# A change to a kernel

A Trainium2 kernel in raw Bass. Each change is traced through the code before it is run; then its result is given, and at the end why.

## The inputs

From the reference program:

~~~python
kernel_name = 'mk_gnn_resnorm_d2_gnn_r32_e9f945'
~~~

The reference program's inputs, by name, type and shape:

~~~text
x: float32 [3125, 128]
src: int32 [100000]
dst: int32 [100000]
edge_attr_16: float32 [100000, 16]
edge_weight: float32 [100000]
node_vec1: float32 [3125, 1]
L0_gnn_w_enc: float32 [128, 128]
L0_gnn_b_enc: float32 [128]
L0_gnn_g_enc: float32 [128]
L0_gnn_be_enc: float32 [128]
L0_gnn_w_time: float32 [32, 1]
L0_gnn_b_time: float32 [32]
L0_gnn_g_time: float32 [32]
L0_gnn_be_time: float32 [32]
L0_gnn_wm: float32 [2, 160, 320]
L0_gnn_bm: float32 [2, 160]
L0_gnn_gm: float32 [2, 160]
L0_gnn_bem: float32 [2, 160]
L0_gnn_wu: float32 [2, 160, 320]
L0_gnn_bu: float32 [2, 160]
L0_gnn_gu: float32 [2, 160]
L0_gnn_beu: float32 [2, 160]
L0_gnn_wg: float32 [2, 1, 160]
L0_gnn_bg: float32 [2, 1]
L0_gnn_w_out: float32 [128, 160]
L0_gnn_b_out: float32 [128]
L1_gnn_Wl: float32 [3, 128, 128]
L1_gnn_bl: float32 [3, 128]
L1_gnn_Wr: float32 [3, 128, 128]
L1_gnn_br: float32 [3, 128]
L1_gnn_We: float32 [3, 16, 128]
L1_gnn_att_w: float32 [3, 4, 32]
L1_gnn_bias: float32 [3, 128]
L1_gnn_gamma: float32 [3, 128]
L1_gnn_beta: float32 [3, 128]
L1_gnn_Wf: float32 [128, 128]
L1_gnn_bf: float32 [128]
~~~

## The kernel

This version passes the check below. Parts that the changes do not touch are left out, as marked.

~~~python
from contextlib import ExitStack
import concourse.bass as bass
from concourse import mybir
F32 = mybir.dt.float32
BF16 = mybir.dt.bfloat16
I32 = mybir.dt.int32
ALU = mybir.AluOpType
ACT = mybir.ActivationFunctionType
AX = mybir.AxisListType
N = 3125
E = 100000
B = 112
NB = 28
# ... lines 14 to 17 left out
T = 812
NQ = T // 4
NG = (NQ + 1) // 2
NCH = (NQ + 7) // 8
# ... lines 22 to 24 left out
D = 160
BIG = -float(2 ** 100)
# ... lines 27 to 33 left out
AREA = 51800
# ... lines 35 to 40 left out
TILES = [0]
# ... lines 42 to 48 left out
    def wait_ge(self, sem, value):
        if value > self.seen.get(sem.name, 0):
            self.eng.wait_ge(sem, value)
            self.seen[sem.name] = value
    def wait_own(self):
        self.wait_ge(*self.last)
    def done(self, inst, sem=None):
        sem = sem or self.own
        inst.then_inc(sem, 1)
        self.count[sem.name] = self.count.get(sem.name, 0) + 1
        self.last = (sem, self.count[sem.name])
        return self.last
def gnn_program(nc, a, out):
    with ExitStack() as ctx:
# ... lines 63 to 73 left out
        ident = sb("ident", [128, 128])
        identb = sb("identb", [128, 128], BF16)
        iota = sb("iota", [128, B])
        ones = sb("ones", [128, 128])
        rmask = sb("rmask", [B, 1])
        padc = sb("padc", [B, 1])
        eps = sb("eps", [128, 1])
        mone = sb("mone", [128, 1])
        AR = sb("AR", [128, AREA])
        PS = [ctx.enter_context(nc.psum_tensor(f"PS{i}", [128, 512], F32)) for i in range(8)]
        cur = [0]
        def carve(n, parts=128):
            r = AR[0:parts, cur[0]:cur[0] + n]
            cur[0] += n
            assert cur[0] <= AREA, cur[0]
            return r
# ... lines 90 to 97 left out
        STE = carve(4 * 1024).rearrange("p (g n) -> p g n", g=4)
# ... lines 99 to 104 left out
        nbeB = carve(D)
# ... lines 106 to 118 left out
        att2B = nbeB[:, 0:128]
        WLx = WPQ1[:, 0:132]
        WEx = WPQ1[0:16, D:D + 132]
        ssq33, tw33, n33 = (carve(NB, B) for _ in range(3))
        mud = carve(2)
# ... lines 124 to 138 stand in the diff
        K4 = carve(128)
        KTC = carve(128)
        cur[0] = u0
        RL = carve(2 * 512).rearrange("p (g n) -> p g n", g=2)
        AB = carve(2 * 528).rearrange("p (g k h c) -> p g k h c", g=2, k=4, h=4)
        PX = carve(3 * 528).rearrange("p (g k h c) -> p g k h c", g=3, k=4, h=4)
        AL = carve(2 * 128).rearrange("p (g h t) -> p g h t", g=2, h=4)
# ... lines 146 to 152 stand in the diff
        NW, FD, FR = carve(4, 1), carve(4, 1), carve(4, 1)
        assert cur[0] <= AREA - 4 * T - TK - NB, cur[0]
# ... lines 155 to 160 stand in the diff
        CR = carve(NB, B)
        one_row = ones[0:1, 0:B]
        k = [0]
        def tmp(n, parts=128):
            r = AR[0:parts, k[0]:k[0] + n]
# ... lines 166 to 199 left out
        RANK = AR[:, e0 + 2 * T + 256:e0 + 2 * T + 320]
# ... lines 201 to 213 left out
        TABQ = tab_flat.rearrange("p (b f) -> p b f", f=D)
# ... lines 215 to 221 left out
        WU1v = WU1.rearrange("p (k f) -> p k f", k=2)
        WU2v = WU2.rearrange("p (k f) -> p k f", k=2)
# ... lines 224 to 231 stand in the diff
        WO1 = WPQ1[:, 0:128]
        WO2 = WPQ2[:, 0:128]
        H2 = AR[0:B, NB * 128:NB * 128 + NB * 128].rearrange("p (b f) -> p b f", f=128)
# ... lines 235 to 237 left out
        LK, LD, CM, SM, AM = (AR[0:1, zs + i * TK:zs + (i + 1) * TK] for i in range(5))
# ... lines 239 to 268 left out
        s_dve, s_act, s_pe = sem("s_dve"), sem("s_act"), sem("s_pe")
        s_tp, s_ts, s_mm, s_aev, s_dev = (sem(n) for n in ("s_tp", "s_ts", "s_mm", "s_aev", "s_dev"))
        s_sum, s_rms, s_sw, s_vt, s_scat, s_acc = (
            sem(n) for n in ("s_sum", "s_rms", "s_sw", "s_vt", "s_scat", "s_acc"))
        s_oh, s_ea, s_turn, s_ste_ev, s_nbx = (sem(n) for n in ("s_oh", "s_ea", "s_turn", "s_ste_ev", "s_nbx"))
# ... lines 274 to 277 left out
        s_e, s_relu, s_att, s_lin = (sem(n) for n in ("s_e", "s_relu", "s_att", "s_lin"))
        s_at, s_s0, s_v, s_car, s_c, s_arg, s_pt, s_f, s_pb, s_r = (
            sem(n) for n in ("s_at", "s_s0", "s_v", "s_car", "s_c", "s_arg", "s_pt", "s_f", "s_pb", "s_r"))
        s_p, s_px, s_oh2, s_scat2, s_acc2, s_rs = (sem(n) for n in ("s_p", "s_px", "s_oh2", "s_scat2", "s_acc2", "s_rs"))
# ... lines 282 to 286 left out
        DV = places("eps identb padea keys neg dl hs cnt sb ge bt ht1 tinit xinit wenc sumsq0 sumsq1 henc "
                    "w0 wu0 src tw0 edge0 m0_0 m0_1 m0_2 m0_3 us0_0 h0_0 us0_1 h0_1 us0_2 h0_2 us0_3 h0_3 "
                    "w1 wu1 edge1 m1_0 m1_1 m1_2 m1_3 us1_0 h1_0 us1_1 h1_1 us1_2 h1_2 us1_3 h1_3 "
                    "on0 x0_0 x0_1 on1 x1_0 x1_1 on2 x2_0 x2_1 on3 x3_0 x3_1 "
                    "ga0 init0 pad0 gedge0 ga1 sum0 var0 hc0_0 hc0_1 hc0_2 hc0_3 "
                    "init1 pad1 gedge1 ga2 sum1 var1 hc1_0 hc1_1 hc1_2 hc1_3 "
# ... lines 293 to 309 left out
        def dev_at(p, b, s=0):
            per = DE.count(p)
            return NB * DE.index(p) + b * per + s + 1 if b >= 0 else 0
        def quad_at(layer, j):
            return layer * NQ + j + 1 if j >= 0 else 0
        def pair_at(layer, u):
            return layer * 2 * NQ + u + 1 if u >= 0 else 0
        def tile_at(layer, t):
            return layer * T + t + 1 if t >= 0 else 0
        def gath_sem(layer, t):
            g = layer * T + t
            return s_g[g % 32], 16 * (g // 32 + 1)
        def ste_slot(layer, t):
            return ((layer - 1) * NG + t // 8) % 4 if layer >= 1 else (t // 8) % 4
        def ste_sem(layer, t):
            g = (layer - 1) * NG + t // 8
            return s_ste[g % 4], 16 * (g // 4 + 1)
        def nb_slot(layer, i):
            return (layer * NG + i // 2) % 4 * 2 + i % 2
        def nl_sem(layer, i):
# ... lines 330 to 333 left out
        def chunk_end(c):
            return min(8 * c + 8, NQ)
        def chunk_at(layer, c):
            return layer * NCH + c + 1 if c >= 0 else 0
        def step_of(j, lag):
            c = (j - lag - 8) // 8
            return c if (j - lag) % 8 == 0 and 0 <= c < NCH else None
# ... lines 341 to 345 left out
        def block_of(cache, name, t):
            g = t // 8
            if cache.get("g") != g:
                _, vs = nc.values_load_multi_w_load_instructions(
                    BT[0:1, g * 8:g * 8 + half(g)], engines=[ENG[name]], min_val=0, max_val=NB,
                    skip_runtime_bounds_check_because="a sum of NB comparisons, so 0 to NB")
                cache["g"], cache["v"] = g, vs
            return cache["v"][t % 8]
        def gpsimd_program(e):
# ... lines 355 to 407 left out
            for layer in range(5):
                if layer < 2:
                    w.wait_ge(s_tab, 16 * (layer + 1))
                    w.wait_ge(s_dve, DV["src"])
                else:
                    w.wait_ge(s_tab, 32 + 32 * (layer - 1))
                for t in range(T):
                    off = bass.IndirectOffsetOnAxis(ap=SRC[:, t:t + 1], axis=0)
# ... lines 416 to 429 stand in the diff
            w = Turn(e, s_o)
            def load(i, dst, src):
# ... lines 432 to 473 left out
            for l in range(2):
# ... lines 475 to 483 left out
                w.wait_ge(s_aev, aev_at(f"tab{l}", NB - 1))
# ... lines 485 to 499 left out
                if l == 0:
# ... lines 501 to 503 left out
                    for g8 in range(NG + 3):
                        if g8 < NG:
                            if g8 == 0:
                                w.wait_ge(s_dve, DV["tw0"])
                            w.wait_ge(s_ea, 2 * g8 - 6)
                            e.dma_start(RG[:, g8 % 4, 0:half(g8), :].rearrange("p t w -> p (t w)"),
                                        recv[:, g8 * 8 * RW:(g8 * 8 + half(g8)) * RW]).then_inc(s_rg[g8 % 4], 16)
                        o8 = g8 - 3
                        if o8 >= 0:
                            w.wait_ge(s_ste_ev, min(2 * o8 + 2, NQ))
                            e.dma_start(ste_d[o8][:, 0:half(o8) * 128], STE[:, o8 % 4, 0:half(o8) * 128]).then_inc(s_st[o8 % 4], 16)
                else:
                    w.wait_ge(s_tab, 32)
                    e.dma_start(LK, KEY[127:128, :]).then_inc(s_lk, 16)
                    e.dma_start(LD[:, 0:T], DL[127:128, :]).then_inc(s_lk, 16)
                    for g8 in range(NG + 8):
                        if g8 < NG:
                            read_ste(e, w, 1, g8)
                        if 2 <= g8 < NG + 2:
                            o8 = g8 - 2
                            w.wait_ge(s_nbx, min(2 * o8 + 2, NQ))
                            n0, hb = 2 * o8 % 8, half(o8) // 4
                            e.dma_start(nbb_d[o8][:, 0:hb * 4 * B], NBB[:, n0:n0 + hb, :, :].rearrange("p g k n -> p (g k n)")).then_inc(
                                s_nb[o8 % 4], 16)
                        if g8 >= 6 and g8 % 4 == 2 and (g8 - 6) // 4 < NCH:
# ... lines 529 to 531 left out
                            e.dma_start(mrow_d[c].unsqueeze(0), MRS[:, c % 2, :]).then_inc(s_ms[c % 2], 16)
# ... lines 533 to 538 left out
            for l in range(3):
# ... lines 540 to 551 left out
                load(i + 1, biB, bc(a["bias"][l], B))
                w.wait_ge(s_dve, DV[f"ga{l}"])
# ... lines 554 to 560 stand in the diff
                        for k4 in range(4):
# ... lines 562 to 570 stand in the diff
                        elif l > 0:
                            w.wait_ge(s_oh2, quad_at(l - 1, NQ - 1))
                        n0, hb = nb_slot(l, 2 * o8), half(o8) // 4
                        e.dma_start(NBB[:, n0:n0 + hb, :, :].rearrange("p g k n -> p (g k n)"), nbb_d[o8][:, 0:hb * 4 * B]).then_inc(
                            nl_sem(l, 2 * o8)[0], 16)
# ... lines 576 to 582 left out
        def mask_slot(l, c):
            return (l * NCH + c) % 2
        def mask_sem(l, c):
            return s_ml[mask_slot(l, c)], 32 * ((l * NCH + c) // 2 + 1)
        def load_masks(e, w, l, c):
            k = l * NCH + c
            if k >= 2:
                w.wait_ge(s_arg, k - 1)
                w.wait_ge(s_r, k - 1)
            e.dma_start(MK[:, k % 2, :], mask_d[c]).then_inc(s_ml[k % 2], 16)
            e.dma_start(MR[:, k % 2, :], mrow_d[c].unsqueeze(0)).then_inc(s_ml[k % 2], 16)
        def read_ste(e, w, layer, g8):
# ... lines 595 to 605 stand in the diff
                w.wait_ge(s_e, pair_at(layer - 2, 2 * (2 * (g8 - 4) + 1) + 1))
            e.dma_start(STE[:, ste_slot(layer, 8 * g8), 0:half(g8) * 128], ste_d[g8][:, 0:half(g8) * 128]).then_inc(
                ste_sem(layer, 8 * g8)[0], 16)
        def scalar_program(e):
# ... lines 610 to 625 left out
            for i in range(28):
                e.dma_start(recv[:, i * (T // 28) * RW:(i + 1) * (T // 28) * RW], PADT).then_inc(s_ld[3], 16)
# ... lines 628 to 642 left out
            def ranks(g):
                w.wait_ge(s_gm, g + 1)
                w.wait_ge(s_rk, g)
                for n in range(TILES[g], TILES[g + 1]):
                    kk = n - TILES[g]
                    w.wait_ge(s_row, (n - 64) // 16 + 1)
                    x = e.activation(junk[:, kk, :], PS[4 + g % 2][:, kk * 128:(kk + 1) * 128], ACT.Relu, bias=mone[:, 0:1],
                                     accum_out=RANK[:, n % 64:n % 64 + 1])
# ... lines 651 to 670 left out
            def root(x, scale, name):
                w.wait_ge(s_dve, DV[name])
                w.wait_ge(s_dve, DV["eps"])
# ... lines 674 to 679 left out
            for l in range(2):
                for b in range(-1, NB):
                    if b + 1 < NB:
                        turn_block(f"tab{l}", b + 1, 0, (b + 1) % 2, HT1, HT2, True)
                    if b >= 0:
                        w.wait_ge(s_mm, mm_at(f"tab{l}", b))
                        w.wait_ge(s_dve, DV["henc"] if l == 0 else DV[f"h0_{b // CH}"])
                        done(e.activation(Z[:, b, 0:D], PS[2 + b % 4][0:B, 0:D], ACT.Copy), s_aev)
                for j in range(-2, NQ):
                    if l == 0 and j + 2 < NQ:
# ... lines 690 to 692 left out
                        done(e.activation(SQB[:, i % 6, :, B:128],
                                          RG[:, (i // 2) % 4, (i % 2) * 4:(i % 2) * 4 + 4, 3:19], ACT.Copy), s_ea)
                    if l == 0 and 0 <= j + 1 < NQ:
                        i, g8 = j + 1, (j + 1) // 2
# ... lines 697 to 703 stand in the diff
                        w.wait_ge(s_oh, quad_at(l, i))
                        w.wait_ge(s_dve, DV["tw0"])
                        if i >= 4:
                            w.wait_ge(s_scat, pair_at(l, 2 * (i - 4) + 1))
                        for kk in range(4):
                            t = 4 * i + kk
                            x = e.activation(SW[:, i % 4, kk, :], SQB[:, i % 6, kk, 0:B], ACT.Copy, scale=W[:, t:t + 1])
                        done(x, s_sw)
                        if l > 0:
                            g8 = i // 2
                            if g8 >= 4:
                                w.wait_ge(s_nb[g8 % 4], 16 * (g8 // 4))
                            done(e.activation(NBB[:, i % 8, :, :], SQB[:, i % 6, :, 0:B], ACT.Copy), s_nbx)
                    if l == 1 and j >= 0 and j % 8 == 0:
                        c = j // 8
# ... lines 719 to 735 stand in the diff
                        turn_block(f"upd{l}", b + 1, 1, 2 + (b + 1) % 2, MT1, MT2, True)
                    if b < 0:
                        continue
                    w.wait_ge(s_mm, mm_at(f"upd{l}", b))
                    w.wait_ge(s_dve, DV[f"m{l}_{b // CH}"])
                    done(e.activation(U[:, b, :], PS[4 + b % 4][0:B, 0:161], ACT.Copy), s_aev)
# ... lines 742 to 747 left out
            for b in range(-1, NB):
# ... lines 749 to 754 left out
                done(e.activation(Z128[:, b, :], PS[2 + b % 4][0:B, 0:128], ACT.Copy), s_aev)
                if b % CH == CH - 1:
                    q, lo = b // CH, b + 1 - CH
                    w.wait_ge(s_dve, DV[f"on{q}"])
                    done(e.activation(n33[:, lo:lo + CH], n33[:, lo:lo + CH], ACT.Sqrt), s_act)
                    done(root(ssq33[:, lo:lo + CH], 1.0 / 128, f"x{q}_0"), s_act)
            for l in range(3):
# ... lines 762 to 802 stand in the diff
                w.wait_ge(s_pe, PM[f"var{l}"])
                done(e.activation(RL[0:B, 0, 0:128], PS[0][0:B, 0:128], ACT.Sqrt, bias=eps[0:B, :], scale=1.0 / N), s_act)
            for b in range(-1, NB):
                if b + 1 < NB:
                    turn_block("fin", b + 1, 0, (b + 1) % 2, HT1, HT2, False)
                if b < 0:
                    continue
# ... lines 810 to 815 left out
        def tensor_program(e):
# ... lines 817 to 855 left out
            def look_up(g):
                w.wait_ge(s_cb, g + 1)
                for n in range(TILES[g], TILES[g + 1]):
                    kk = n - TILES[g]
# ... lines 860 to 894 left out
            w.wait_ge(s_pool, PL["ident"])
            w.wait_ge(s_w[0], 16 * 11)
            for b in range(-1, NB):
# ... lines 898 to 904 left out
                w.wait_ge(s_dev, dev_at("enc", b - 2))
# ... lines 906 to 908 left out
            for l in range(2):
                p = f"tab{l}"
                for b in range(-1, NB):
# ... lines 912 to 920 left out
                    w.wait_ge(s_dev, dev_at(p, b - 4))
                    e.matmul(PS[bk][0:B, 0:320], HT1[:, b % 3, :], WPQ1, start=True, stop=False)
                    done(e.matmul(PS[bk][0:B, 0:320], HT2[:, b % 3, :], WPQ2, start=False, stop=True), s_mm)
                cp = {}
                for j in range(-2, NQ + 2):
                    if l == 0 and 0 <= j + 1 < NQ:
# ... lines 927 to 929 left out
                        w.wait_ge(s_ste_ev, i - 1)
                        for kk in range(4):
                            x = e.transpose(PS[6 + i % 2][:, kk * 128:(kk + 1) * 128], SQB[:, i % 6, kk, :], ident[:, :])
                        done(x, s_turn)
                    if l == 1 and j >= 1 and j % 8 == 1:
                        c = j // 8
# ... lines 936 to 967 stand in the diff
                        turn_block(p, b + 1, 0, H, (b + 1) % 2, True)
                        w.wait_ge(s_dve, DV[f"m{l}_{(b + 1) // CH}"])
                        turn_block(p, b + 1, 1, Z, 2 + (b + 1) % 2, True)
                    if b < 0:
                        continue
# ... lines 973 to 992 left out
            for l in range(3):
                p = f"gat{l}"
                hsrc = X if l == 0 else H2
                for b in range(-1, NB):
# ... lines 997 to 1004 left out
                    w.wait_ge(s_dev, dev_at(p, b - 2, 1))
                    e.matmul(PS[2 + b % 2][0:B, 0:132], HT1[:, b % 3, :], WLx, start=True, stop=True)
                    done(e.matmul(PS[4 + b % 2][0:B, 0:132], HT1[:, b % 3, :], WRx, start=True, stop=True), s_mm)
                cp = {}
                def scat(i):
                    w.wait_ge(s_px, quad_at(l, i))
                    w.wait_ge(s_oh2, quad_at(l, i))
# ... lines 1012 to 1063 stand in the diff
                w.wait_ge(s_dve, DV[f"sum{l}"])
                done(e.matmul(PS[0][0:B, 0:128], ones[0:B, 0:B], RL[0:B, 0, 0:128], start=True, stop=True), s_pe)
                w.wait_ge(s_dve, DV[f"var{l}"])
                done(e.matmul(PS[0][0:B, 0:128], ones[0:B, 0:B], RL[0:B, 0, 0:128], start=True, stop=True), s_pe)
# ... lines 1068 to 1079 left out
        def vector_program(e):
            w = Turn(e, s_vown)
            done = w.done
            def v(inst):
                w.done(inst)
# ... lines 1085 to 1104 left out
            w.wait_ge(s_pool, PL["ident"])
# ... lines 1106 to 1269 left out
            for l in range(2):
# ... lines 1271 to 1289 left out
                for b in range(NB):
                    w.wait_ge(s_aev, aev_at(f"tab{l}", b))
# ... lines 1292 to 1331 left out
                def onehot(i):
                    if i >= 6:
                        w.wait_ge(s_sw, quad_at(l, i - 6))
# ... lines 1335 to 1359 left out
                def chunk_masks(c):
# ... lines 1361 to 1363 left out
                    kt, o, r, t0 = KTC, MKS[:, c % 2, :], MRS[:, c % 2, :], 32 * c
# ... lines 1365 to 1380 left out
                    done(e.tensor_scalar(o[:, 1:128], o[:, 1:128], BIG, None, ALU.mult), s_mk)
                for j in range(-2, NQ + 2):
                    if j + 2 < NQ:
                        onehot(j + 2)
                    if l == 1 and j == 0:
                        w.wait_ge(s_tab, 32)
# ... lines 1387 to 1408 stand in the diff
                                    w.wait_ge(*acc_done)
# ... lines 1410 to 1415 stand in the diff
                    Ab = ACC1[:, lo:lo + CH, :]
                    w.wait_own()
                    m = e.tensor_tensor(M, Ab[:, :, D:161].to_broadcast([B, CH, D]), over(nbeB[0:B, :]), ALU.mult)
# ... lines 1419 to 1482 left out
            for l in range(3):
# ... lines 1484 to 1497 left out
                def scans(c):
                    mk = MK[:, mask_slot(l, c), :]
# ... lines 1500 to 1518 stand in the diff
                    v(e.tensor_tensor_scan(GE_[:, ::-1], r[:, 511:383:-1], BE_[:, ::-1], BIG, ALU.add, ALU.max))
                    w.wait_own()
                    v(e.tensor_tensor_scan(GL_, r[:, 128:256], BL_, BIG, ALU.add, ALU.max))
                    w.wait_own()
                    v(e.scalar_tensor_tensor(vn[:, :, 0], g4[:, :, 31], r[:, 737:738], vr[:, :, 32], ALU.add, ALU.max))
                    v(e.tensor_tensor(NW, v0.rearrange("p (h t) -> p h t", h=4)[:, :, 0], g4[:, :, 0], ALU.max))
# ... lines 1525 to 1529 left out
                    done(e.tensor_tensor(FD, vr[:, :, 0], NW, ALU.subtract), s_car)
                def args(c):
# ... lines 1532 to 1548 stand in the diff
                            skip_runtime_bounds_check_because="a sum of NB comparisons, so 0 to NB")
# ... lines 1550 to 1556 stand in the diff
                            w.wait_ge(*acc_done_[0])
                            o = ACC2[:, bass.ds(block_of(cs, "vector", t), 1), :, :]
                            x = e.tensor_tensor(o, o, PS[6 + v_ % 2][0:B, (t % 2) * 132:(t % 2 + 1) * 132].rearrange(
# ... lines 1560 to 1578 stand in the diff
                            w.wait_ge(s_lin, quad_at(l, j - 2))
                        done(e.tensor_tensor(
                            AB[:, j % 2, :, :, 0:32], RL[:, j % 2, :].rearrange("p (k h c) -> p k h c", k=4, h=4),
                            attB.unsqueeze(1).to_broadcast([128, 4, 128]).rearrange("p k (h c) -> p k h c", h=4), ALU.mult), s_att)
                        w.wait_ge(s_att, quad_at(l, j))
                        c = j // 8
                        if c >= 2:
                            w.wait_ge(s_at, chunk_at(l, c - 2))
                        done(e.tensor_reduce(AL[:, c % 2, :, 4 * j % 32:4 * j % 32 + 4].rearrange("p h t -> p t h"),
                                             AB[:, j % 2, :, :, :], AX.X, ALU.add), s_lin)
                w.wait_ge(s_acc2, pair_at(l, 2 * NQ - 1))
# ... lines 1590 to 1680 left out
~~~

## The check

Each version is built for the chip and then run in the instruction-level simulator with its race detector on. The run must end, and the outputs must be finite and agree with the reference within bounds. A version can fail by a data race, a semaphore race, a deadlock, NaN or inf, wrong values, a read of memory that it has not written, or a refusal by the build. The simulator fills memory that was never written with NaN and refuses most reads of bytes that still belong to an earlier tile.

## Change 1, to the kernel above

~~~diff
--- before.py
+++ after.py
@@ -124,15 +124,18 @@
         GC = carve(2)
         SGN = beB_[:, :]
         ring0 = cur[0]
+        xq0 = cur[0]
         XJ = carve(32 * D)
         SQB = carve(6 * 512).rearrange("p (g k n) -> p g k n", g=6, k=4)
         NBB = carve(16 * B).bitcast(BF16).rearrange("p (g k n) -> p g k n", g=8, k=4)
+        XQ = AR[:, xq0:xq0 + 12 * 528]
+        SQ4 = AR[:, xq0 + 6400:xq0 + 8192].rearrange("p (g k n) -> p g k n", g=4, k=4)
         u0 = cur[0]
         RG = carve(4 * 8 * RW).rearrange("p (g t w) -> p g t w", g=4, w=RW)
         SW = carve(4 * 4 * B).rearrange("p (g k n) -> p g k n", g=4, k=4)
-        VB = carve(3 * 644).rearrange("p (g k n) -> p g k n", g=3, k=4)
+        VB = carve(6 * 322).rearrange("p (g k n) -> p g k n", g=6, k=2)
         JK = carve(D)
-        SSQ = carve(4 * 8).rearrange("p (g n) -> p g n", g=4)
+        SSQ = carve(8 * 4).rearrange("p (g n) -> p g n", g=8)
         MKS = carve(2 * 193).bitcast(BF16).rearrange("p (g n) -> p g n", g=2)
         MRS = carve(2 * 738, 1).rearrange("p (g n) -> p g n", g=2)
         E2 = carve(TK, 1)
@@ -146,7 +149,8 @@
         MK = carve(2 * 193).bitcast(BF16).rearrange("p (g n) -> p g n", g=2)
         MR = carve(2 * 738, 1).rearrange("p (g n) -> p g n", g=2)
         SF, SR, SS = carve(128), carve(128), carve(128)
-        PT = carve(2 * 128).rearrange("p (g n) -> p g n", g=2)
+        PT = carve(128)
+        PB = carve(2 * 128).rearrange("p (g n) -> p g n", g=2)
         CC = carve(2)
         VR = carve(2 * 132, 1).rearrange("p (g h t) -> p g h t", g=2, h=4)
         BL_, GL_, BE_, GE_ = (carve(128, 1) for _ in range(4))
@@ -155,6 +159,7 @@
         cur[0] = AREA - 4 * T - TK - NB
         KEY = carve(TK)
         SRC = carve(T).bitcast(I32)
+        WDL = AR[:, cur[0]:cur[0] + 2 * T]
         W = carve(T)
         DL = carve(T)
         BT = carve(T, 1).bitcast(I32)
@@ -224,8 +229,8 @@
         XJ1 = XJ.rearrange("p (g f) -> p g f", f=D)
         HZ = AR[:, NB * 128:NB * 128 + 17 * 528]
         def xj2(t):
-            s = (t // 4) % 24
-            r = HZ[:, s * 528:(s + 1) * 528] if s < 17 else XJ[:, (s - 17) * 528:(s - 16) * 528]
+            s = (t // 4) % 32
+            r = HZ[:, s * 528:(s + 1) * 528] if s < 17 else XQ[:, (s - 17) * 528:(s - 16) * 528] if s < 29 else WDL[:, (s - 29) * 528:(s - 28) * 528]
             return r.rearrange("p (k f) -> p k f", k=4)
         U = acc_flat[:, 0:NB * 161].rearrange("p (b f) -> p b f", f=161)
         Z128 = Z[:, :, 0:128]
@@ -416,14 +421,14 @@
                     done_, _ = gath_sem(layer, t)
                     if layer < 2:
                         if t >= 32:
-                            w.wait_ge(s_sum, quad_at(layer, t // 4 - 8))
+                            w.wait_ge(s_sum, pair_at(layer, 2 * (t // 4 - 8) + 1))
                         e.indirect_dma_start(out=XJ1[:, t % 32, :], out_offset=None, in_=tabs_d[0][:, :],
                                              in_offset=off).then_inc(done_, 16)
                     else:
                         if t >= 32:
                             w.wait_ge(s_e, pair_at(layer - 2, 2 * (t // 4 - 8) + 1))
-                        if t >= 96:
-                            w.wait_ge(s_px, quad_at(layer - 2, t // 4 - 24))
+                        if t >= 128:
+                            w.wait_ge(s_px, quad_at(layer - 2, t // 4 - 32))
                         e.indirect_dma_start(out=xj2(t)[:, t % 4, :], out_offset=None, in_=tabs_d[1][:, :],
                                              in_offset=off).then_inc(done_, 16)
         def sync_program(e):
@@ -554,7 +559,7 @@
                 e.dma_start(TABG[B:128, :, :], WEx.unsqueeze(1).to_broadcast([16, NB + 1, 132])).then_inc(s_tab, 16)
                 w.wait_ge(s_dve, DV[f"pad{l}"])
                 e.dma_start(tabs_d[1].rearrange("(b p) f -> p b f", p=B), Z132).then_inc(s_tab, 16)
-                for g8 in range(NG + 5):
+                for g8 in range(NG + 9):
                     if l == 0 and g8 == 0:
                         for k2 in range(2):
                             w.wait_ge(s_ms[k2], 32 * (NCH // 2))
@@ -562,9 +567,11 @@
                             w.wait_ge(s_nb[k4], 16 * len(range(k4, NG, 4)))
                     if g8 < NG:
                         read_ste(e, w, l + 2, g8)
-                    if g8 == 0 or g8 % 4 == 2 and g8 // 4 + 1 < NCH:
-                        load_masks(e, w, l, 0 if g8 == 0 else g8 // 4 + 1)
-                    o8 = g8 - 5
+                    if g8 < 2:
+                        load_masks(e, w, l, g8)
+                    elif g8 >= 13 and g8 % 4 == 1 and g8 // 4 - 1 < NCH:
+                        load_masks(e, w, l, g8 // 4 - 1)
+                    o8 = g8 - 9
                     if o8 >= 0:
                         if o8 >= 4:
                             w.wait_ge(s_oh2, quad_at(l, 2 * o8 - 7))
@@ -595,11 +602,11 @@
             if layer == 1 and g8 == 0:
                 for k4 in range(4):
                     w.wait_ge(s_st[k4], 16 * len(range(k4, NG, 4)))
-                w.wait_ge(s_sum, quad_at(0, NQ - 1))
+                w.wait_ge(s_sum, pair_at(0, 2 * NQ - 1))
             if layer == 1:
-                w.wait_ge(s_sum, quad_at(1, 2 * (g8 - 4) + 1))
+                w.wait_ge(s_sum, pair_at(1, 4 * (g8 - 4) + 3) if g8 >= 4 else 0)
             elif g8 < 4:
-                w.wait_ge(s_sum, quad_at(1, NQ - 1))
+                w.wait_ge(s_sum, pair_at(1, 2 * NQ - 1))
                 if layer > 2:
                     w.wait_ge(s_e, pair_at(layer - 3, 2 * NQ - 1))
             else:
@@ -697,7 +704,7 @@
                         w.wait_ge(s_turn, i + 1)
                         if g8 >= 4:
                             w.wait_ge(s_st[g8 % 4], 16 * (g8 // 4))
-                            w.wait_ge(s_sum, quad_at(0, 2 * (g8 - 4) + 1))
+                            w.wait_ge(s_sum, pair_at(0, 4 * (g8 - 4) + 3))
                         done(e.activation(STE[:, g8 % 4, (i % 2) * 512:(i % 2) * 512 + 512], PS[6 + i % 2][:, :], ACT.Copy), s_ste_ev)
                     if 0 <= j + 1 < NQ:
                         i = j + 1
@@ -719,17 +726,18 @@
                         w.wait_ge(s_kx, c)
                         done(e.activation(K4.rearrange("p (h t) -> p h t", h=4),
                                           KEY[:, 32 * c:32 * c + 32].unsqueeze(1).to_broadcast([128, 4, 32]), ACT.Copy), s_k4)
-                    if 0 <= j:
-                        w.wait_ge(s_sum, quad_at(l, j))
-                        if j >= 4:
-                            w.wait_ge(s_vt, quad_at(l, j - 4))
-                        for kk in range(4):
-                            t = 4 * j + kk
+                    for u in (2 * j, 2 * j + 1):
+                        if u < 0:
+                            continue
+                        w.wait_ge(s_sum, pair_at(l, u))
+                        if u >= 8:
+                            w.wait_ge(s_vt, pair_at(l, u - 8))
+                        for t in (2 * u, 2 * u + 1):
                             w.wait_own()
-                            done(e.activation(JK, PS[(t // 2) % 4][:, (t % 2) * D:(t % 2 + 1) * D], ACT.Square,
-                                              accum_out=SSQ[:, j % 4, kk:kk + 1]))
+                            done(e.activation(JK, PS[u % 4][:, (t % 2) * D:(t % 2 + 1) * D], ACT.Square,
+                                              accum_out=SSQ[:, u % 8, t % 2:t % 2 + 1]))
                         w.wait_own()
-                        done(e.activation(SSQ[:, j % 4, 4:8], SSQ[:, j % 4, 0:4], ACT.Sqrt, bias=eps[:, :], scale=1.0 / D), s_rms)
+                        done(e.activation(SSQ[:, u % 8, 2:4], SSQ[:, u % 8, 0:2], ACT.Sqrt, bias=eps[:, :], scale=1.0 / D), s_rms)
                 for b in range(-1, NB):
                     if b + 1 < NB:
                         turn_block(f"upd{l}", b + 1, 0, (b + 1) % 2, HT1, HT2, True)
@@ -762,41 +770,37 @@
                 p = f"gat{l}"
                 for b in range(NB):
                     turn_block(p, b, 0, b % 2, HT1, HT2, False)
-                for j in range(NQ + 14):
+                for j in range(NQ + 20):
                     def relu(u):
                         i, kk = u // 2, u % 2 * 2
                         w.wait_ge(s_e, pair_at(l, u))
                         if i >= 2:
                             w.wait_ge(s_lin, quad_at(l, i - 2))
                         w.wait_ge(s_dve, DV[f"ga{l}"])
-                        o = PS[u % 3][:, 0:264].rearrange("p (k f) -> p k f", k=2)
+                        o = PS[u % 4][:, 0:264].rearrange("p (k f) -> p k f", k=2)
                         e.activation(AB[:, i % 2, kk:kk + 2, :, 32], o[:, :, 128:132], ACT.Copy)
                         done(e.activation(RL[:, i % 2, kk * 128:kk * 128 + 256].rearrange("p (k f) -> p k f", k=2),
                                           o[:, :, 0:128], ACT.Relu), s_relu)
-                    c = step_of(j, 3)
+                    c = step_of(j, 9)
                     if c is not None:
                         w.wait_ge(s_arg, chunk_at(l, c))
-                        w.wait_ge(s_pb, chunk_at(l, c - 2) if c >= 2 else 0)
-                        done(e.activation(PT[:, c % 2, :], SS, ACT.Exp), s_pt)
                         w.wait_ge(s_r, chunk_at(l, c - 1))
+                        done(e.activation(PT, SS, ACT.Exp), s_pt)
                         done(e.activation(FR, FD, ACT.Exp), s_f)
-                    if 12 <= j and j - 12 < NQ:
-                        i = j - 12
+                    c = step_of(j, 12)
+                    if c is not None:
+                        w.wait_ge(s_r, chunk_at(l, c))
+                        done(e.activation(PB[:, c % 2, :], PS[4][:, 0:128], ACT.Copy), s_pb)
+                    if 20 <= j:
+                        i = j - 20
                         w.wait_ge(*nl_sem(l, i))
-                        if i >= 6:
-                            w.wait_ge(s_scat2, pair_at(l, 2 * (i - 6) + 1))
-                        done(e.activation(SQB[:, i % 6, :, 0:B], NBB[:, nb_slot(l, i), :, :], ACT.Copy), s_oh2)
-                    if 13 <= j:
-                        i = j - 13
-                        if i < NQ:
-                            c = i // 8
-                            w.wait_ge(s_pb, chunk_at(l, c))
-                            if i >= 3:
-                                w.wait_ge(s_scat2, pair_at(l, 2 * (i - 3) + 1))
-                            t0 = 4 * i % 32
-                            done(e.activation(
-                                PX[:, i % 3, :, :, 32], PS[4][:, 0:128].rearrange(
-                                    "p (h t) -> p t h", h=4)[:, t0:t0 + 4, :], ACT.Copy), s_p)
+                        if i >= 4:
+                            w.wait_ge(s_scat2, pair_at(l, 2 * (i - 4) + 1))
+                        done(e.activation(SQ4[:, i % 4, :, :], NBB[:, nb_slot(l, i), :, :], ACT.Copy), s_oh2)
+                        c, t0 = i // 8, 4 * i % 32
+                        w.wait_ge(s_pb, chunk_at(l, c))
+                        done(e.activation(PX[:, i % 3, :, :, 32], PB[:, c % 2, :].rearrange(
+                            "p (h t) -> p t h", h=4)[:, t0:t0 + 4, :], ACT.Copy), s_p)
                     if j < NQ:
                         relu(2 * j)
                         relu(2 * j + 1)
@@ -936,32 +940,32 @@
                         w.wait_ge(s_k4, c + 1)
                         w.wait_ge(s_mk, c)
                         done(e.matmul(PS[6][:, 0:128], K4, ident[:, :], start=True, stop=True), s_kx)
-                    if 2 <= j:
-                        i = j - 2
-                        w.wait_ge(s_vt, quad_at(l, i))
-                        w.wait_ge(s_sw, quad_at(l, i))
-                        for v_ in (2 * i, 2 * i + 1):
+                    for u in (2 * j, 2 * j + 1):
+                        v_ = u - 4
+                        if 0 <= v_:
+                            w.wait_ge(s_vt, pair_at(l, v_))
+                            w.wait_ge(s_sw, quad_at(l, v_ // 2))
                             w.wait_ge(s_acc, pair_at(l, v_ - 2) if v_ >= 2 else 0)
                             for t in (2 * v_, 2 * v_ + 1):
-                                x = e.matmul(PS[4 + v_ % 2][0:B, (t % 2) * 161:(t % 2 + 1) * 161], SW[:, i % 4, t % 4, :],
-                                             VB[:, i % 3, t % 4, :], start=True, stop=True, skip_group_check=True)
+                                x = e.matmul(PS[4 + v_ % 2][0:B, (t % 2) * 161:(t % 2 + 1) * 161], SW[:, (t // 4) % 4, t % 4, :],
+                                             VB[:, v_ % 6, t % 2, :], start=True, stop=True, skip_group_check=True)
                             done(x, s_scat)
-                    if 0 <= j < NQ:
-                        if l == 0:
-                            w.wait_ge(s_ste_ev, j + 1)
-                        else:
-                            w.wait_ge(*ste_sem(1, 4 * j))
-                        if j >= 2:
-                            w.wait_ge(s_vt, quad_at(l, j - 2))
-                        w.wait_ge(s_dev, dev_at(f"tab{l}", NB - 1))
-                        w.wait_ge(s_dve, DV["bt"])
-                        for t in range(4 * j, 4 * j + 4):
-                            o = PS[(t // 2) % 4][:, (t % 2) * D:(t % 2 + 1) * D]
-                            e.matmul(o, STE[0:B, ste_slot(l, t), (t % 8) * 128:(t % 8 + 1) * 128],
-                                     TABQ[0:B, bass.ds(block_of(cp, "tensor", t), 1), :], start=True, stop=False, skip_group_check=True)
-                            w.wait_ge(*gath_sem(l, t))
-                            x = e.matmul(o, ident[:, :], XJ1[:, t % 32, :], start=False, stop=True, skip_group_check=True)
-                        done(x, s_sum)
+                        if 0 <= u < 2 * NQ:
+                            if l == 0:
+                                w.wait_ge(s_ste_ev, j + 1)
+                            else:
+                                w.wait_ge(*ste_sem(1, 4 * j))
+                            if u >= 4:
+                                w.wait_ge(s_vt, pair_at(l, u - 4))
+                            w.wait_ge(s_dev, dev_at(f"tab{l}", NB - 1))
+                            w.wait_ge(s_dve, DV["bt"])
+                            for t in (2 * u, 2 * u + 1):
+                                o = PS[u % 4][:, (t % 2) * D:(t % 2 + 1) * D]
+                                e.matmul(o, STE[0:B, ste_slot(l, t), (t % 8) * 128:(t % 8 + 1) * 128],
+                                         TABQ[0:B, bass.ds(block_of(cp, "tensor", t), 1), :], start=True, stop=False, skip_group_check=True)
+                                w.wait_ge(*gath_sem(l, t))
+                                x = e.matmul(o, ident[:, :], XJ1[:, t % 32, :], start=False, stop=True, skip_group_check=True)
+                            done(x, s_sum)
                 p = f"upd{l}"
                 for b in range(-1, NB):
                     if b + 1 < NB:
@@ -1012,52 +1016,49 @@
                     for v_ in (2 * i, 2 * i + 1):
                         w.wait_ge(s_acc2, pair_at(l, v_ - 2) if v_ >= 2 else 0)
                         for t in (2 * v_, 2 * v_ + 1):
-                            x = e.matmul(PS[6 + v_ % 2][0:B, (t % 2) * 132:(t % 2 + 1) * 132], SQB[:, i % 6, t % 4, 0:B],
+                            x = e.matmul(PS[6 + v_ % 2][0:B, (t % 2) * 132:(t % 2 + 1) * 132], SQ4[:, i % 4, t % 4, :],
                                          PX[:, i % 3, t % 4, :, :].rearrange("p h c -> p (h c)"), start=True, stop=True, skip_group_check=True)
                         done(x, s_scat2)
-                for j in range(NQ + 14):
+                for j in range(NQ + 23):
                     def pair(u):
-                        if u >= 3:
-                            w.wait_ge(s_relu, pair_at(l, u - 3))
+                        if u >= 4:
+                            w.wait_ge(s_relu, pair_at(l, u - 4))
                         w.wait_ge(s_dev, dev_at(p, NB - 1, 1))
                         w.wait_ge(s_tab, 32 + 32 * (l + 1))
                         for t in (2 * u, 2 * u + 1):
-                            o = PS[u % 3][:, (t % 2) * 132:(t % 2 + 1) * 132]
+                            o = PS[u % 4][:, (t % 2) * 132:(t % 2 + 1) * 132]
                             w.wait_ge(*ste_sem(l + 2, t))
                             e.matmul(o, STE[:, ste_slot(l + 2, t), (t % 8) * 128:(t % 8 + 1) * 128],
                                      TABG[:, bass.ds(block_of(cp, "tensor", t), 1), :], start=True, stop=False, skip_group_check=True)
                             w.wait_ge(*gath_sem(l + 2, t))
                             x = e.matmul(o, ident[:, :], xj2(t)[:, t % 4, :], start=False, stop=True, skip_group_check=True)
                         done(x, s_e)
-                    c = step_of(j, 1)
+                    c = step_of(j, 2)
                     if c is not None:
                         w.wait_ge(s_lin, quad_at(l, chunk_end(c) - 1))
                         w.wait_ge(s_arg, chunk_at(l, c - 1))
-                        done(e.transpose(PS[3][:, 0:128], AL[:, c % 2, :, :].rearrange("p h t -> p (h t)"), ident[:, :]), s_at)
-                    c = step_of(j, 2)
+                        done(e.transpose(PS[5][:, 0:128], AL[:, c % 2, :, :].rearrange("p h t -> p (h t)"), ident[:, :]), s_at)
+                    c = step_of(j, 5)
                     if c is not None:
                         w.wait_ge(s_s0, chunk_at(l, c))
-                        w.wait_ge(s_rs, chunk_at(l, c - 1))
-                        e.matmul(PS[5][0:1, 0:128], SS[:, 0:1], ident[:, :], start=True, stop=True, skip_group_check=True)
-                        done(e.matmul(PS[5][0:1, 128:256], SS[:, 127:128], ident[:, :], start=True, stop=True, skip_group_check=True), s_v)
-                    c = step_of(j, 3)
+                        e.matmul(PS[5][0:1, 128:256], SS[:, 0:1], ident[:, :], start=True, stop=True, skip_group_check=True)
+                        done(e.matmul(PS[5][0:1, 256:384], SS[:, 127:128], ident[:, :], start=True, stop=True, skip_group_check=True), s_v)
+                    c = step_of(j, 8)
                     if c is not None:
                         w.wait_ge(s_car, chunk_at(l, c))
-                        w.wait_ge(s_arg, chunk_at(l, c - 1))
-                        e.matmul(PS[5][:, 256:257], GL_, ones[0:1, 0:1], start=True, stop=True, skip_group_check=True)
-                        done(e.matmul(PS[5][:, 257:258], GE_, ones[0:1, 0:1], start=True, stop=True, skip_group_check=True), s_c)
-                    c = step_of(j, 4)
+                        e.matmul(PS[5][:, 384:385], GL_, ones[0:1, 0:1], start=True, stop=True, skip_group_check=True)
+                        done(e.matmul(PS[5][:, 385:386], GE_, ones[0:1, 0:1], start=True, stop=True, skip_group_check=True), s_c)
+                    c = step_of(j, 11)
                     if c is not None:
                         w.wait_ge(s_pt, chunk_at(l, c))
-                        if c >= 1:
-                            w.wait_ge(s_p, quad_at(l, chunk_end(c - 1) - 1))
-                        done(e.transpose(PS[4][:, 0:128], PT[:, c % 2, :], ident[:, :]), s_pb)
+                        w.wait_ge(s_rs, chunk_at(l, c - 1))
+                        e.transpose(PS[4][:, 0:128], PT, ident[:, :])
                         w.wait_ge(s_f, chunk_at(l, c))
-                        e.matmul(PS[5][0:B, 260:264], MR[:, mask_slot(l, c), 512:624], FR, start=True, stop=False, skip_group_check=True)
-                        done(e.matmul(PS[5][0:B, 260:264], MR[:, mask_slot(l, c), 624:736], ones[0:1, 0:4],
+                        e.matmul(PS[4][0:B, 128:132], MR[:, mask_slot(l, c), 512:624], FR, start=True, stop=False, skip_group_check=True)
+                        done(e.matmul(PS[4][0:B, 128:132], MR[:, mask_slot(l, c), 624:736], ones[0:1, 0:4],
                                       start=False, stop=True, skip_group_check=True), s_r)
-                    if 14 <= j + 0 and j - 14 < NQ:
-                        scat(j - 14)
+                    if 23 <= j:
+                        scat(j - 23)
                     if j < NQ:
                         pair(2 * j)
                         pair(2 * j + 1)
@@ -1387,22 +1388,9 @@
                         tile_rows()
                     if l == 1 and j >= 2 and j % 8 == 2 and j // 8 < NCH:
                         chunk_masks(j // 8)
-                    if 1 <= j <= NQ:
-                        i = j - 1
-                        w.wait_ge(s_rms, quad_at(l, i))
-                        v(e.reciprocal(SSQ[:, i % 4, 0:4], SSQ[:, i % 4, 4:8]))
-                        w.wait_own()
-                        if i >= 3:
-                            w.wait_ge(s_scat, pair_at(l, 2 * (i - 3) + 1))
-                        for kk in range(4):
-                            t = 4 * i + kk
-                            x = e.scalar_tensor_tensor(
-                                VB[:, i % 3, kk, 0:D], PS[(t // 2) % 4][:, (t % 2) * D:(t % 2 + 1) * D],
-                                SSQ[:, i % 4, kk:kk + 1], nbeB, ALU.mult, ALU.max)
-                        done(x, s_vt)
-                    if 2 <= j:
-                        i = j - 2
-                        for v_ in (2 * i, 2 * i + 1):
+                    for u in (2 * j, 2 * j + 1):
+                        v_ = u - 3
+                        if 0 <= v_ < 2 * NQ:
                             w.wait_ge(s_scat, pair_at(l, v_))
                             for t in (2 * v_, 2 * v_ + 1):
                                 if t > 0:
@@ -1410,6 +1398,17 @@
                                 o = ACC1[:, bass.ds(block_of(cv, "vector", t), 1), 0:161]
                                 x = e.tensor_tensor(o, o, PS[4 + v_ % 2][0:B, (t % 2) * 161:(t % 2 + 1) * 161].unsqueeze(1), ALU.add)
                                 acc_done = w.done(x, s_acc if t % 2 else None)
+                        if 0 <= u < 2 * NQ:
+                            w.wait_ge(s_rms, pair_at(l, u))
+                            v(e.reciprocal(SSQ[:, u % 8, 0:2], SSQ[:, u % 8, 2:4]))
+                            if u >= 6:
+                                w.wait_ge(s_scat, pair_at(l, u - 6))
+                            w.wait_own()
+                            for t in (2 * u, 2 * u + 1):
+                                x = e.scalar_tensor_tensor(
+                                    VB[:, u % 6, t % 2, 0:D], PS[u % 4][:, (t % 2) * D:(t % 2 + 1) * D],
+                                    SSQ[:, u % 8, t % 2:t % 2 + 1], nbeB, ALU.mult, ALU.max)
+                            done(x, s_vt)
                 w.wait_ge(s_tab, 16 * (l + 1))
                 for q, lo in enumerate(range(0, NB, CH)):
                     M = Z[:, lo:lo + CH, 0:D]
@@ -1500,19 +1499,19 @@
                     w.wait_ge(s_at, chunk_at(l, c))
                     w.wait_ge(*mask_sem(l, c))
                     w.wait_ge(s_pt, chunk_at(l, c - 1))
-                    v(e.tensor_tensor_scan(SF, mk[:, 0:128], PS[3][:, 0:128], BIG, ALU.add, ALU.max))
-                    v(e.tensor_tensor_scan(SR[:, ::-1], mk[:, 128:0:-1], PS[3][:, 127::-1], BIG, ALU.add, ALU.max))
+                    v(e.tensor_tensor_scan(SF, mk[:, 0:128], PS[5][:, 0:128], BIG, ALU.add, ALU.max))
+                    v(e.tensor_tensor_scan(SR[:, ::-1], mk[:, 128:0:-1], PS[5][:, 127::-1], BIG, ALU.add, ALU.max))
                     w.wait_own()
                     done(e.tensor_tensor(SS, SF, SR, ALU.max), s_s0)
                 def carries(c):
                     r, vr, vn = MR[:, mask_slot(l, c), :], VR[:, c % 2, :, :], VR[:, (c + 1) % 2, :, :]
                     g4, e4 = GL_.rearrange("p (h t) -> p h t", h=4), GE_.rearrange("p (h t) -> p h t", h=4)
-                    v0, v1 = PS[5][0:1, 0:128], PS[5][0:1, 128:256]
+                    v0, v1 = PS[5][0:1, 128:256], PS[5][0:1, 256:384]
                     w.wait_ge(s_v, chunk_at(l, c))
                     w.wait_ge(s_c, chunk_at(l, c - 1))
                     w.wait_ge(s_f, chunk_at(l, c - 1))
                     v(e.tensor_copy(vr[:, :, 1:33], v1.rearrange("p (h t) -> p h t", h=4)))
-                    v(e.tensor_tensor(BE_, PS[5][0:1, 1:129], r[:, 256:384], ALU.add))
+                    v(e.tensor_tensor(BE_, PS[5][0:1, 129:257], r[:, 256:384], ALU.add))
                     w.wait_own()
                     v(e.tensor_tensor(BL_.rearrange("p (h t) -> p h t", h=4), vr[:, :, 0:32],
                                       r[:, 0:128].rearrange("p (h t) -> p h t", h=4), ALU.add))
@@ -1532,17 +1531,18 @@
                     mk = MK[:, mask_slot(l, c), :]
                     w.wait_ge(s_c, chunk_at(l, c))
                     w.wait_ge(s_v, chunk_at(l, c))
-                    v(e.tensor_copy(CC, PS[5][:, 256:258]))
+                    v(e.tensor_copy(CC, PS[5][:, 384:386]))
                     w.wait_own()
                     v(e.scalar_tensor_tensor(SS, mk[:, 129:257], CC[:, 0:1], SS, ALU.add, ALU.max))
                     w.wait_own()
                     v(e.scalar_tensor_tensor(SS, mk[:, 257:385], CC[:, 1:2], SS, ALU.add, ALU.max))
                     w.wait_own()
-                    done(e.tensor_tensor(SS, PS[3][:, 0:128], SS, ALU.subtract), s_arg)
+                    done(e.tensor_tensor(SS, PS[5][:, 0:128], SS, ALU.subtract), s_arg)
                 def add_quad(i):
                     if i % 8 == 0:
                         c = i // 8
                         w.wait_ge(s_r, chunk_at(l, c))
+                        w.wait_ge(s_pb, chunk_at(l, c))
                         t = max(4 * i - 1, 0)
                         _, (rb,) = nc.values_load_multi_w_load_instructions(
                             BT[0:1, t:t + 1], engines=[ENG["vector"]], min_val=0, max_val=NB,
@@ -1550,7 +1550,7 @@
                         o = ACC2[:, bass.ds(rb, 1), :, :]
                         w.wait_ge(*acc_done_[0])
                         acc_done_[0] = w.done(e.tensor_tensor(
-                            o, o, PS[5][0:B, 260:264].unsqueeze(1).unsqueeze(3).to_broadcast([B, 1, 4, 33]), ALU.mult), s_rs)
+                            o, o, PS[4][0:B, 128:132].unsqueeze(1).unsqueeze(3).to_broadcast([B, 1, 4, 33]), ALU.mult), s_rs)
                     for v_ in (2 * i, 2 * i + 1):
                         w.wait_ge(s_scat2, pair_at(l, v_))
                         for t in (2 * v_, 2 * v_ + 1):
@@ -1560,19 +1560,21 @@
                                 "p (a h c) -> p a h c", a=1, h=4), ALU.add)
                             acc_done_[0] = w.done(x, s_acc2 if t % 2 else None)
                 acc_done_ = [(s_vown, 0)]
-                for j in range(NQ + 14):
-                    for lag, step in ((1, scans), (2, carries), (3, args)):
+                for j in range(NQ + 21):
+                    for lag, step in ((2, scans), (5, carries), (8, args)):
                         c = step_of(j, lag)
                         if c is not None:
                             step(c)
-                    if 13 <= j and j - 13 < NQ:
-                        i = j - 13
+                    if 21 <= j:
+                        add_quad(j - 21)
+                    if 20 <= j and j - 20 < NQ:
+                        i = j - 20
                         w.wait_ge(s_p, quad_at(l, i))
+                        if i >= 3:
+                            w.wait_ge(s_scat2, pair_at(l, 2 * (i - 3) + 1))
                         done(e.tensor_tensor(
                             PX[:, i % 3, :, :, 0:32], xj2(4 * i)[:, :, 0:128].rearrange("p k (h c) -> p k h c", h=4),
                             PX[:, i % 3, :, :, 32:33].to_broadcast([128, 4, 4, 32]), ALU.mult), s_px)
-                    if 14 <= j:
-                        add_quad(j - 14)
                     if j < NQ:
                         w.wait_ge(s_relu, pair_at(l, 2 * j + 1))
                         if j >= 2:
~~~

### Trace

1. Hunks in order.
- Carve: `XQ` (12 x 528) and `SQ4` (4 x 4 x 112) are aliased onto `XJ`/`SQB`; `VB` becomes six half-quads; `SSQ` becomes eight pair slots.
- `PT` becomes one buffer and `PB` gets two; `WDL` aliases `W` and `DL`.
- `xj2` grows from 24 to 32 slots.
- gpsimd, `read_ste` and the scalar `STE` evacuation count `s_sum` in pairs; the `s_px` distance becomes 32 quads.
- sync: the NBB reload lags 9 groups, and masks load at new steps.
- scalar/tensor/vector for layers 0 and 1: quad steps become pair steps (`s_sum`, `s_rms`, `s_vt`).
- GAT scalar: pair banks `PS[u % 4]`, lags 9 and 12, a new `PB` copy, and `s_oh2`/`s_p` at lag 20.
- GAT tensor: PS[5] holds at, v and c; PS[4] holds pb and r; scatter lags 23.
- GAT vector: lags 2, 5, 8; px at 20, add at 21.

2. Aliases. `XJ` is 5120 floats, `SQB` 3072, `NBB` 1792. `XQ` covers offsets 0 to 6336 and `SQ4` 6400 to 8192, which is exactly the end of `SQB`, so they meet neither each other nor `NBB`. `WDL` has 2 x 812 = 1624 floats against 3 x 528 = 1584. Slots 17 to 28 lie in `XQ` and 29 to 31 in `WDL`. Could a layer 2 gather overwrite `W` while `SW` still reads it? That gather waits `s_tab` at 64, raised behind sync's `pad0` wait. Vector gets there after its last `s_scat`, which follows `s_sw`. Closed. `VB` (1932) and `SSQ` (32) keep their sizes; `PT`+`PB` grow by 128 floats, which is small.

3. Pair counts in layers 0 and 1. Old quad 2(g8-4)+1 is last covered by pair 4(g8-4)+3, which is what `pair_at(1, 4 * (g8 - 4) + 3)` states. The gather distance `2 * (t // 4 - 8) + 1` matches too.

4. Layer 0/1 pipeline. Tensor at u issues scatter u-4, then pair u after `s_vt` of u-4, so bank `PS[u % 4]` is free. Scalar squares u after `s_sum`; SSQ slot u%8 waits `s_vt` of u-8. Vector at u waits `s_scat` of u-3, then `s_rms` of u, and VB slot u%6 waits `s_scat` of u-6. Is there a cycle? Scatter u-3 sits at tensor step u+1, behind pair u, which of the pair signals needs only `s_vt` of u-4. At u=6: scatter 3 follows pair 6, which needs vt 2, already given. The last trip, u = 2·203+2 = 408, adds v_=405, the last pair. No cycle.

5. GAT chunk chain, NQ=203, NCH=26. `step_of(j, 2)` gives j=8c+10; lags 5, 8, 11 give 8c+13, 8c+16, 8c+19. For bank 5: the transpose waits `s_arg` of c-1; scans give `s_s0`; the v matmuls follow it; carries give `s_car`; the c matmuls follow that; args give `s_arg`. Every handover is waited for. Does `start=True` at columns 128 and 384 spoil columns 0:128 for args? On the PSUM page the Trainium skill says that only bits are cleared and unwritten bytes keep their data. The columns are disjoint.

6. Bank 4. Tensor writes 0:128 and 128:132, signalling once with `s_r`. Scalar copies 0:128 to `PB` and raises `s_pb`. Vector's rescale reads 128:132 only after `w.wait_ge(s_pb, chunk_at(l, c))`, so ACT and DVE do not meet in the bank. The next transpose waits `s_rs` of c-1, and `PT` is rewritten only after `s_r` of c-1. That closes it.

7. Sync masks. c=2 loads at g8=13, needing `s_r` of chunk 0, raised at tensor j=19; STE groups through 13 (quads through 27) are already issued. c=25 loads at g8=105, inside the 111 trips. NBB at o8=4 (g8=13) waits `s_oh2` of quad 1, which is scalar j=21. No deadlock appears.

8. `PX` in the GAT loop. Its declaration still reads `PX = carve(3 * 528)`, and every use indexes `i % 3`. The removed scalar block had `if i >= 3: w.wait_ge(s_scat2, pair_at(l, 2 * (i - 3) + 1))` ahead of writing column 32. In the new block the only `s_scat2` wait is `if i >= 4: w.wait_ge(s_scat2, pair_at(l, 2 * (i - 4) + 1))`, sized for the four slots of `SQ4`. The moved i-3 wait sits in vector, before columns 0:32. Is scalar's write of `PX[:, i % 3, :, :, 32]` still ordered behind scatter i-3, which reads the whole slot?

9. By hand, l=0. Scalar j=20, 21, 22 write slots 0, 1, 2. At j=23, i=3, the slot is 0 again, and `i >= 4` is false, so no `s_scat2` wait is made at all. Scatter 0 reads slot 0 on tensor at j=23 (`scat(j - 23)`). What has scalar seen by then?
- From `relu` at j=22 it has `s_e` for pair 45, raised at tensor j=22, before scatter 0 is issued.
- `s_lin` of quad 20 shows vector past px 0, hence the vector read of column 32, but not the matmul.
- `s_pb` is scalar's own chunk 0 count.
- `nl_sem(l, 3)` comes from a sync load at o8=1, which has no `s_oh2` wait.
- 23-9 and 23-12 are not multiples of 8, so no chunk wait occurs.

None reaches scatter 0. The `activation` for quad 3 can therefore write column 32 of slot 0 while the scatter 0 matmuls still read it or have not run.

10. A middle trip, j=103, i=83: the `s_scat2` wait covers quad 79 and `s_e` of pair 205 covers scatter j-24 = 79, while slot 83%3=2 was last used by quad 80, whose scatter is at tensor j=103. Still one short. At the tail, j=222, i=202, there is no relu, so scalar waits only for scatter 198 where 199 is needed. Vector's wait for i-3 comes after scalar's `s_p` and so cannot hold the scalar write back.

11. `SQ4` itself is sound: slot i%4 waits scatter i-4. `PB` slot c%2 is rewritten at j=8c+20, by which time scatter 8c-5 has been waited for, past the last reader 8c-9.

12. Weighing. Space, pair counts, bank sharing and mask loading all close. The unordered scalar write to `PX` column 32 against the scatter matmul is present on every schedule as a missing order, first at quad 3 of the first GAT layer; whether numbers also change depends on timing. The race detector should report it before any output is compared.

Verdict before the run: it fails with a data race (chance of passing: 5 in 100).

### Result

The version failed with a data race.

~~~text
RaceCondition: Single-core race (core 0)
WRITE(AR) without proper synchronization with prior op READ(AR) which is PE instruction #11598, but this WRITE is only synchronized with PE instructions through #11597.
Prior Instruction I-71991 :  PE Matmult wait:S[s_oh2]>=1 out=[dt.float32@PS6_set:[[512, 112], [1, 132]]] in=[dt.float32@AR_set+42011:[[51800, 128], [1, 132]], dt.float32@AR_set+36347:[[51800, 128], [1, 112]]] start_tensor_calc=True stop_tensor_calc=True tile_size=(128, 128) tile_position=(0, 0) 
Current Instruction I-30333 : ACT Activation out=[dt.float32@AR_set+42043:[[51800, 128], [33, 16]]] in=[dt.float32@AR_set+46237:[[51800, 128], [1, 4], [32, 4]], 0, 1, 0] func=ActivationFunctionType.Copy  update:S[s_p]++1
~~~

## Trying a fix

Steps 8 and 9 found this: the ACT write at 42043, column 32 of the `PX` slot at 42011, raises `s_p`, and nothing orders it behind PE instruction #11598; it is ordered only through #11597. Scalar must wait on `s_scat2` for scatter i-3 before writing; that wait also covers `SQ4`.

~~~diff
--- before.py
+++ after.py
@@ -795,6 +795,6 @@
                         i = j - 20
                         w.wait_ge(*nl_sem(l, i))
-                        if i >= 4:
-                            w.wait_ge(s_scat2, pair_at(l, 2 * (i - 4) + 1))
+                        if i >= 3:
+                            w.wait_ge(s_scat2, pair_at(l, 2 * (i - 3) + 1))
                         done(e.activation(SQ4[:, i % 4, :, :], NBB[:, nb_slot(l, i), :, :], ACT.Copy), s_oh2)
                         c, t0 = i // 8, 4 * i % 32
~~~

Scalar trip 20+i now waits for scatter i-3, which tensor issues in the same trip, before its pairs. That scatter needs `s_px` of i-3 and `s_acc2` of i-4, both from vector trip 17+i, and nothing that scalar raises after the new wait, so no cycle closes. The larger count covers `SQ4` as well. The risk left is a second fault that this early stop hid, in the new `WDL` slots or in bank 4 or 5. Chance of passing: 84 in 100.

The patched version passed the check.

The pass shows the race gone and the schedule free of deadlock in the check; the patched version was not run on a chip. The wait supplies the missing order. It also holds the `SQ4` copy to scatter i-3 where its four slots need only i-4, so that copy gives up one quad of slack. Vector's own i-3 wait is redundant: `add_quad(i-1)`, ahead of it in the same trip, has already waited for the scatters of quad i-1, and `s_p` now carries the order too.

## Why change 1 failed

No engine may overwrite a slot before its last reader has finished; the rule comes from the message. Before the change, scalar itself waited for scatter i-3 ahead of its `PX` copy. The Trainium skill's overview says that engines run in parallel and synchronize only through semaphores, so a chip could scatter wrong values (not run).

The trace in hindsight. The forecast before the run was right. Steps 8 to 10 decided it, and they hold.

One slip, in step 4: "The last trip, u = 2·203+2 = 408". The loop ends at j = 204, so u reaches 409; there vector's `v_` = 406 fails the guard, while tensor issues scatter 405. Pair 405 is indeed the last added, at u = 408, so nothing else moves.

The patched version keeps the changed banks, masks and aliases, which settles the doubts about them for the check only.

To carry over. When a change moves a slot-reuse wait to another engine or gives neighbouring buffers different depths, check that every engine writing the slot is held, before its own write, by a wait, its own or one carried by a semaphore it waits on, whose distance is no greater than that buffer's slot count.
